# A change to a kernel

A Trainium2 kernel in raw Bass for eight cores. Each change is traced through the code before it is run; then its result is given, and at the end why.

## The inputs

From the reference program:

~~~python
kernel_name = 'mk_adaln_d1_jaxref_1024_7c2897'
def setup_inputs(seed: int = 0):
    np.random.seed(seed)
    _w = jnp.asarray
    def _L0_attn_setup():
        import jax, jax.numpy as jnp
        import numpy as np
        B, L, D = (4, 4096, 1024)
        NEG_BIG = -1e+30
        def log_g(x):
            return jnp.where(x >= 0.0, jnp.log(jax.nn.relu(x) + 0.5), -jax.nn.softplus(-x))
        key = jax.random.key(seed)
        ks = jax.random.split(key, 4)
        std = np.sqrt(2.0 / D)
        x = jax.random.normal(ks[0], (B, L, D), dtype=jnp.float32)
        W_f = jax.random.normal(ks[1], (D, D), dtype=jnp.float32) * std
        W_i = jax.random.normal(ks[2], (D, D), dtype=jnp.float32) * std
        W_h = jax.random.normal(ks[3], (D, D), dtype=jnp.float32) * std
        b_f = jnp.zeros((D,), dtype=jnp.float32)
        b_i = jnp.zeros((D,), dtype=jnp.float32)
        b_h = jnp.zeros((D,), dtype=jnp.float32)
        return {'x': x, 'W_f': W_f, 'b_f': b_f, 'W_i': W_i, 'b_i': b_i, 'W_h': W_h, 'b_h': b_h}
    _L0_attn_in = _L0_attn_setup()
    def _L0_ffn_setup():
        import jax, jax.numpy as jnp
        import numpy as np
        QB = 127.0
        EPS = 1e-05
        def _ste(x, q):
            return x + jax.lax.stop_gradient(q - x)
        def bitlinear(x, W, b):
            w_scale = jnp.clip(jnp.mean(jnp.abs(W)), EPS, None)
            Wq = _ste(W, jnp.clip(jnp.round(W / w_scale), -1.0, 1.0) * w_scale)
            x_scale = jnp.clip(jnp.max(jnp.abs(x), axis=-1, keepdims=True), EPS, None)
            xq = _ste(x, jnp.clip(jnp.round(x * (QB / x_scale)), -QB - 1.0, QB) * (x_scale / QB))
            return jnp.einsum('bnd,hd->bnh', xq, Wq) + b
        key = jax.random.key(seed)
        k0, k1, k2 = jax.random.split(key, 3)
        B, N, D = (8, 4096, 1024)
        H = int(D * 4.0)
        x = jax.random.normal(k0, (B, N, D), dtype=jnp.float32)
        W1 = jax.random.normal(k1, (H, D), dtype=jnp.float32) * 0.02
        b1 = jnp.zeros((H,), dtype=jnp.float32)
        W2 = jax.random.normal(k2, (D, H), dtype=jnp.float32) * 0.02
        b2 = jnp.zeros((D,), dtype=jnp.float32)
        return {'x': x, 'W1': W1, 'b1': b1, 'W2': W2, 'b2': b2}
    _L0_ffn_in = _L0_ffn_setup()
    _L0_c = _w((lambda *s: np.random.randn(*s).astype(np.float32) * 0.05)(8, 1024))
    _L0_wmod = _w((lambda *s: np.random.randn(*s).astype(np.float32) * 0.05)(1024, 6 * 1024) * (1024 ** -0.5))
    _d = {
        "L0_attn_x": _L0_attn_in["x"],
        "L0_attn_W_f": _L0_attn_in["W_f"],
        "L0_attn_b_f": _L0_attn_in["b_f"],
        "L0_attn_W_i": _L0_attn_in["W_i"],
        "L0_attn_b_i": _L0_attn_in["b_i"],
        "L0_attn_W_h": _L0_attn_in["W_h"],
        "L0_attn_b_h": _L0_attn_in["b_h"],
        "L0_ffn_W1": _L0_ffn_in["W1"],
        "L0_ffn_b1": _L0_ffn_in["b1"],
        "L0_ffn_W2": _L0_ffn_in["W2"],
        "L0_ffn_b2": _L0_ffn_in["b2"],
        "L0_c": _L0_c,
        "L0_wmod": _L0_wmod,
    }
    _x0 = _d["L0_attn_x"]
    _d["L0_attn_x"] = jax.random.normal(jax.random.fold_in(jax.random.key(seed), 1), (8, 2048, 1024), dtype=_x0.dtype)
    del _x0
    return _d
~~~

## The kernel

This version passes the check below. Parts that the changes do not touch are left out, as marked.

~~~python
import numpy as np
import concourse.bass as bass
import concourse.mybir as mybir
from concourse.bass_utils import run_bass_kernel_spmd
F32 = mybir.dt.float32
BF16 = mybir.dt.bfloat16
F16 = mybir.dt.float16
FP8 = mybir.dt.float8e4
U16 = mybir.dt.uint16
AF = mybir.ActivationFunctionType
ALU = mybir.AluOpType
AX = mybir.AxisListType
B, L, D, HID = 8, 2048, 1024, 4096
KC = D // 128
HC = HID // 128
NT = 512
T = L // NT
NP = HC // 2
RING = 12
PRE = 15
# ... lines 21 to 32 left out
def stream_jobs():
    jobs = [("mod", j) for j in range(PRE, 24)]
    n, m = 0, 24
    for half in range(2, 7):
        for c in ABS_PLAN[half]:
            if c == "m":
                jobs.append(("mod", m))
                m += 1
            else:
                jobs.append(("abs", 0, n))
# ... lines 43 to 58 stand in the diff
            s = n % 10
        elif n < t2:
            s = (n - t1) % 5
        else:
            s = (0, 1, 2, 3, 4, 10, 11)[(n - t2) % 7]
# ... lines 64 to 69 left out
def bank_users():
    users = [("st", 0, 0), ("st", 0, 1)]
    for q in range(4 * 2 * T):
        users += [("mix", q, gi) for gi in range(3)]
        t, e = q // 8, q % 8
        if e == (5 if t == 0 else 4) and t < 3:
# ... lines 76 to 89 stand in the diff
    nc = bass.Bass("TRN2", target_bir_lowering=False)
    def din(name, shape, dt=F32):
        return nc.dram_tensor(name, shape, dt, kind="ExternalInput").ap()
    xL = din("xL", [T, 128, KC * NT])
# ... lines 94 to 101 left out
    w2qd = nc.dram_tensor("w2qd", [KC, 128, HC * 128], FP8, kind="Internal").ap()
    def sb(name, shape, dt):
        return nc.alloc_sbuf_tensor(name, shape, dt).ap()
    X = sb("X", [128, T * KC * NT], BF16)
    HS = [sb("HS0", [128, KC * NT], BF16), sb("HS1", [128, KC * NT], BF16)]
    W1Q = sb("W1Q", [128, HC * 1024], FP8)
    RG = [sb("RG%d" % i, [128, 1024], F32) for i in range(5)]
    R = sb("R", [128, 44 * 1024], BF16)
# ... lines 110 to 114 left out
    MB = sb("MB", [128, NT], BF16)
    RB = sb("RB", [128, NT], BF16)
    MSQ = sb("MSQ", [128, NT], F32)
    B127 = sb("B127", [128, NT], BF16)
    BS1a = sb("BS1a", [128, NT], F32)
    SX = sb("SX", [128, 4 * NT], F32)
    LMX = sb("LMX", [128, 2 * NT], BF16)
# ... lines 122 to 126 left out
    GBW = sb("GBW", [128, KC], F32)
# ... lines 128 to 140 left out
    BS1 = [BS1a, SX[:, 0:NT]]
    BS2 = [SX[:, NT:2 * NT], SX[:, 2 * NT:3 * NT]]
    MC = MSQ[:, 0:256].bitcast(BF16)
    DGB = MSQ[:, 256:512].bitcast(BF16)
    SQ = W1Q[:, 24 * 1024:32 * 1024].bitcast(BF16)
    CBC = W1Q[:, 20 * 1024:24 * 1024].bitcast(F32)
    def kib(a, b):
        return R[:, a * 512:b * 512]
    def mw(e):
        return kib(6 * e, 6 * e + 6)
    G = [kib(48, 56).bitcast(F32), kib(56, 64).bitcast(F32)]
    S = [kib(64, 72).bitcast(F32), SX[:]]
    LT = [kib(72, 80).bitcast(F32), kib(80, 88).bitcast(F32)]
    PRM = [W1Q[:, i * 4096:(i + 1) * 4096].bitcast(F32) for i in range(5)]
    PRM += [kib(48 + 4 * i, 52 + 4 * i).bitcast(F32) for i in range(10)]
    H1 = [kib(0, 32), kib(32, 64)]
# ... lines 157 to 168 stand in the diff
    B1V, B2V = CPF[:, 24:56], CPF[:, 56:64]
    for col, val in ((64, EPS_LN), (65, -0.5), (66, -MAGIC), (67, 0.0)):
        nc.const_aps.register(F32, val, CPF[:, col:col + 1])
    def sem(name):
        return nc.alloc_semaphore(name)
    sCN = sem("consts")
    sON = sem("ones")
# ... lines 176 to 183 stand in the diff
    sSil = sem("silu_c")
    sCb = sem("c_copied")
    sMod = sem("mod_done")
# ... lines 187 to 190 left out
    sMn = sem("ln_mean")
    sVr = sem("ln_var")
    sRs = sem("ln_rstd")
# ... lines 194 to 199 left out
    sX2 = sem("x2")
    sAbA = sem("abs_act")
    sAbD = sem("abs_dve")
    sAsum = sem("abs_sum")
    sAmm = sem("abs_mm")
    sWsc = sem("w_scale")
    sTm = sem("tern_round")
    sTq = sem("tern_sign")
# ... lines 208 to 212 left out
    sBv = sem("scale_evac")
    sXq = sem("x_quant")
    sF1 = sem("ffn1_mm")
    sE1 = sem("ffn1_scale")
    sGe = sem("gelu")
    sHq = sem("h_quant")
    sF2 = sem("ffn2_mm")
    sO1 = sem("out_scale")
    sO2 = sem("out_add")
    def xt(t, k=None, n=1):
        o = t * KC * NT
        if k is None:
            return X[:, o:o + KC * NT]
        return X[:, o + k * NT:o + (k + n) * NT]
    def ch(buf, k, n=1):
        return buf[:, k * NT:(k + n) * NT]
    def wide(ap, n):
        return ap.rearrange("p (n c) -> p n c", n=n)
    def rep(ap, n):
        return ap.unsqueeze(1).to_broadcast([128, n, NT])
    def slot(s):
        return MODC[:, s * 8:(s + 1) * 8]
    def ring_slot(n):
        return RG[SLOT[n]]
    def ring_wait(E, n):
        E.wait_ge(sRing[SLOT[n]], 16 * SLOT_N[n])
    def item_abs(m, i):
        return job_index("abs", m, i)
    def item_tern(m, i):
        return job_index("tern", m, i)
    def wait_ring_free(E, n):
# ... lines 244 to 250 stand in the diff
        job = JOBS[p]
        if job[0] == "mod":
            E.wait_ge(sMod, job[1] + 1)
        elif job[0] == "tern":
            E.wait_ge(sTq, 32 * job[1] + job[2] + 1)
# ... lines 256 to 264 left out
    def bank(*user):
        return PS[bank_pos(*user) % 8]
    def wait_bank_free(E, *user):
# ... lines 268 to 273 left out
        elif u[0] == "st" and u[2] == 0:
            E.wait_ge(sMn, u[1] + 1)
        elif u[0] == "st":
            E.wait_ge(sVr, u[1] + 1)
        elif u[0] == "abs":
# ... lines 279 to 284 stand in the diff
            return wmodC[job[1]]
        return (w1T if job[1] == 0 else w2T)[job[2]]
    def sync_program(E):
        def load_item(n):
# ... lines 289 to 327 stand in the diff
        E.dma_start(out=wide(xt(0), KC), in_=wide(xL[0], KC)).then_inc(sX[0], 16)
        E.memset(ONB[:], 1.0)
        E.memset(ONF[:], 1.0).then_inc(sON, 1)
        E.wait_ge(sPr[5], 16)
        E.dma_start(out=mw(0), in_=wmx[0]).then_inc(sMW[0], 16)
        E.wait_ge(sPr[10], 16)
        E.dma_start(out=mw(1), in_=wmx[1]).then_inc(sMW[1], 16)
# ... lines 335 to 337 left out
        E.dma_start(out=wide(xt(1), KC), in_=wide(xL[1], KC)).then_inc(sX[1], 16)
        for e in range(4, KC):
            E.dma_start(out=mw(e), in_=wmx[e]).then_inc(sMW[e], 16)
        ring_wait(E, job_index("mod", 20))
        E.dma_start(out=wide(xt(2), KC), in_=wide(xL[2], KC)).then_inc(sX[2], 16)
        E.wait_ge(sMix, 3 * 10)
        E.dma_start(out=wide(xt(3), KC), in_=wide(xL[3], KC)).then_inc(sX[3], 16)
        def tern_round(m, i):
            n = item_tern(m, i)
            ring_wait(E, n)
            E.wait_ge(sWsc, m + 1)
            E.tensor_scalar(ring_slot(n), ring_slot(n), WSI[:, m:m + 1], MAGIC,
# ... lines 350 to 356 stand in the diff
            for i in range(4):
                tern_round(1, 4 * d + i)
            if d >= 1:
                store_w2q(d - 1)
        store_w2q(KC - 1)
    def tensor_program(E):
        def stats(n, src):
            slot_sq = SQ if n < 5 else HS[(n % 4) % 2]
            b0, b1 = (bank("st", n, 0), bank("st", n, 1)) if n < 5 else (PS[6], PS[7])
            if n < 5:
                wait_bank_free(E, "st", n, 0)
            for k in range(KC):
                E.matmul(b0[:, :], ONB[:], ch(src, k), start=(k == 0), stop=(k == KC - 1))
            if n < 5:
                wait_bank_free(E, "st", n, 1)
            E.wait_ge(sSq, 2 * n + 2)
            for k in range(KC):
                i = E.matmul(b1[:, :], ONB[:], ch(slot_sq, k), start=(k == 0),
                             stop=(k == KC - 1))
            i.then_inc(sSt, 1)
        def abs_sum(m):
            b = bank("abs") if m == 0 else PS[6]
            if m == 0:
                wait_bank_free(E, "abs")
            E.wait_ge(sAsum, m + 1)
            E.matmul(b[:, 0:1], ONF[:], ASUM[:, m:m + 1], start=True,
                     stop=True).then_inc(sAmm, 1)
        def max_transposes(c):
            t = bank("tp") if c == 0 else PS[6]
            if c == 0:
                wait_bank_free(E, "tp")
            E.wait_ge(sMc, c + 1)
            for b in range(4):
                i = E.matmul(t[:, b * 128:(b + 1) * 128], MC[:, b * 128:(b + 1) * 128],
                             IDB[:], start=True, stop=True)
            i.then_inc(sTp, 1)
        def scale_bcast(c):
            b0, b1 = (bank("bc", 0), bank("bc", 1)) if c == 0 else (PS[6], PS[7])
            if c == 0:
                wait_bank_free(E, "bc", 0)
                wait_bank_free(E, "bc", 1)
            E.wait_ge(sDg, c + 1)
            E.matmul(b0[:, :], ONB[:], DGB[:], start=True, stop=True)
            E.matmul(b1[:, :], ONF[:], DGF[c][:], start=True, stop=True).then_inc(sBc, 1)
        def mix_group(q):
# ... lines 402 to 404 left out
            for gi in range(3):
                wait_bank_free(E, "mix", q, gi)
                b = bank("mix", q, gi)
                for k in range(KC):
                    if e == 0 and gi == 0:
                        E.wait_ge(sHh, 8 * t + k + 1)
                    i = E.matmul(b[:, :],
                                 mw(e)[:, gi * 1024 + k * 128:gi * 1024 + (k + 1) * 128],
                                 ch(HS[t % 2], k), start=(k == 0), stop=(k == KC - 1))
                i.then_inc(sMix, 1)
        def ffn1_pair(t, p):
            g = NP * t + p
            bank = 2 * (g % 3)
            if g >= 3:
                E.wait_ge(sE1, g - 2)
# ... lines 420 to 427 stand in the diff
                E.wait_ge(sXq, 2 * (t + 1))
            for c in range(2):
                hc = 2 * p + c
                for k in range(KC):
                    i = E.matmul(PS[bank + c][:, :],
# ... lines 433 to 452 stand in the diff
        E.wait_ge(sX[0], 16)
        stats(0, xt(0))
        for q in range(8 * T):
            t, e = q // 8, q % 8
            mix_group(q)
            if e == (5 if t == 0 else 4) and t < 3:
                stats(t + 1, xt(t + 1))
# ... lines 460 to 469 stand in the diff
            if p == 1:
                E.wait_ge(sBv, 1)
                E.wait_ge(sX2, 16)
                stats(5, xt(1))
            if p == 9:
                E.wait_ge(sMn, 6)
                E.wait_ge(sVr, 6)
                max_transposes(1)
            if p == 12:
                scale_bcast(1)
        for p in range(NP):
            ffn1_pair(1, p)
            if p == 3:
                E.wait_ge(sBv, 2)
# ... lines 484 to 520 stand in the diff
        E.dma_start(out=IDF[:], in_=idn).then_inc(sCN, 16)
        E.wait_ge(sCN, 48)
        E.activation(CBC, CBC, AF.Silu).then_inc(sSil, 1)
        def squares(n, half, src):
            slot_sq = SQ if n < 5 else HS[(n % 4) % 2]
            if 1 <= n < 5:
                E.wait_ge(sSt, n)
            E.activation(ch(slot_sq, 4 * half, 4), src, AF.Square).then_inc(sSq, 1)
        def mean(n):
            E.wait_ge(sSt, n + 1)
            if n >= 1:
                E.wait_ge(sNa, n)
            b = bank("st", n, 0) if n < 5 else PS[6]
            E.activation(MB[:], b[:, :], AF.Identity, scale=1.0 / D)
            E.activation(MSQ[:], b[:, :], AF.Square, scale=1.0 / D).then_inc(sMn, 1)
        def rstd(n):
            E.wait_ge(sVr, n + 1)
            E.activation(MSQ[:], MSQ[:], AF.Ln, bias=EPS_LN).then_inc(sA, ca.up())
            E.wait_ge(sA, ca.n)
            E.activation(RB[:], MSQ[:], AF.Exp, scale=-0.5).then_inc(sRs, 1)
        def evac(q):
            h, e, i = q // 4, q % 8, q % 4
            if i == 0 and h >= 2:
                E.wait_ge(sX2, 4 * (h - 1))
            E.wait_ge(sMix, 3 * q + 1)
            E.activation(ch(S[h % 2], i), bank("mix", q, 0)[:, :], AF.Softplus, scale=-1.0,
                         bias=NBF[:, e:e + 1]).then_inc(sEvA, 1)
            E.wait_ge(sMix, 3 * q + 2)
            E.activation(ch(LT[h % 2], i), bank("mix", q, 1)[:, :], AF.Softplus, scale=-1.0,
                         bias=NBI[:, e:e + 1]).then_inc(sEvA, 1)
            E.wait_ge(sMix, 3 * q + 3)
            E.activation(ch(G[h % 2], i), bank("mix", q, 2)[:, :], AF.Identity,
                         bias=BHP[:, e:e + 1]).then_inc(sEvA, 1)
        def gate_sig(h):
            E.wait_ge(sD, h + 1)
            E.activation(S[h % 2], S[h % 2], AF.Sigmoid, scale=-1.0)
            E.activation(LT[h % 2], G[h % 2], AF.Sigmoid, bias=-0.5).then_inc(sTh, 1)
# ... lines 558 to 562 left out
        def tern_sign(m, i):
            n = item_tern(m, i)
            E.wait_ge(sTm, 32 * m + i + 1)
            if m == 0:
                if i == 20:
                    E.wait_ge(sCb, 1)
# ... lines 569 to 580 stand in the diff
            E.wait_ge(sBc, c + 1)
            b0, b1 = (bank("bc", 0), bank("bc", 1)) if c == 0 else (PS[6], PS[7])
            E.activation(b127, b0[:, :], AF.Identity)
            E.activation(bs[:], b1[:, :], AF.Identity).then_inc(sBv, 1)
        def gelu_pair(t, p):
            g = NP * t + p
# ... lines 587 to 593 stand in the diff
                E.activation(ch(H1[t % 2], hc), ch(ET[g % 2], c), AF.Gelu,
                             bias=B1V[:, hc:hc + 1]).then_inc(sGe, 1)
        E.wait_ge(sX[0], 16)
        squares(0, 0, xt(0, 0, 4))
        squares(0, 1, xt(0, 4, 4))
        mean(0)
        rstd(0)
        n_abs = 0
        n_tern = 0
        for h in range(2 * T):
            t, s = h // 2, h % 2
            for i in range(4):
                evac(4 * h + i)
                if t == 0 and s == 1 and i < 2:
                    if i == 0:
                        E.wait_ge(sX[1], 16)
                    squares(1, i, xt(1, 4 * i, 4))
                if t in (1, 2) and s == 0 and i in (0, 2):
                    if i == 0:
                        E.wait_ge(sX[t + 1], 16)
                    squares(t + 1, i // 2, xt(t + 1, 2 * i, 4))
                if h == 5 and i in (0, 2):
                    if i == 0:
                        E.wait_ge(sX2, 8)
# ... lines 618 to 627 stand in the diff
                    if h == 6:
                        rstd(4)
                    if h >= 1:
                        gate_sig(h - 1)
                    if 2 <= h < 7:
                        for r in range(ABS_PLAN[h].count("a")):
                            while ABS_KIND[n_abs] != "a":
# ... lines 635 to 646 stand in the diff
        E.wait_ge(sX2, 16)
        squares(5, 0, xt(1, 0, 4))
        squares(5, 1, xt(1, 4, 4))
        for p in range(NP):
            gelu_pair(0, p)
            if p < 10:
                tern_sign(0, 12 + 2 * p)
                tern_sign(0, 13 + 2 * p)
# ... lines 655 to 657 left out
            if p == 1:
                mean(5)
            if p == 2:
                rstd(5)
            if p == 11:
                scale_evac(1, BS1[1], B127X)
        for p in range(NP):
            gelu_pair(1, p)
            if p < 10:
                abs_item(1, 12 + 2 * p)
# ... lines 668 to 701 stand in the diff
        def small(i):
            i.then_inc(sV, q_.up())
        def settle():
# ... lines 705 to 710 left out
        def mod_col(j):
            if j < PRE:
                E.wait_ge(sPr[j], 16)
                w = PRM[j]
            else:
                ring_wait(E, job_index("mod", j))
                w = ring_slot(job_index("mod", j))
            c = CBG if j >= 40 else CBC
            E.scalar_tensor_tensor(w[:], w[:], 1.0, c, ALU.mult, ALU.mult,
                                   accum_out=MODC[:, j:j + 1]).then_inc(sMod, 1)
        def var(n):
            E.wait_ge(sMn, n + 1)
            b = bank("st", n, 1) if n < 5 else PS[7]
            E.scalar_tensor_tensor(MSQ[:], b[:, :], 1.0 / D, MSQ[:], ALU.mult,
                                   ALU.subtract).then_inc(sVr, 1)
        def norm_sub(n, half, src):
            buf = HS[(n % 4) % 2]
            E.wait_ge(sRs, n + 1)
            small(E.tensor_tensor(wide(ch(buf, 4 * half, 4), 4), wide(src, 4), rep(MB, 4),
                                  ALU.subtract))
        def norm_mul(n, half, last):
            buf = HS[(n % 4) % 2]
            settle()
            i = E.tensor_tensor(wide(ch(buf, 4 * half, 4), 4), wide(ch(buf, 4 * half, 4), 4),
# ... lines 735 to 739 left out
        def affine(n, k, mul, add, done):
            c = ch(HS[(n % 4) % 2], k)
            E.tensor_scalar(c, c, mul[:, k:k + 1], add[:, k:k + 1], ALU.mult,
                            ALU.add).then_inc(done, 1)
        def sign_floor(dst, src, extra):
            small(E.tensor_scalar(dst[:], src, 0.0, 2.0, ALU.is_ge, ALU.mult))
            small(E.tensor_scalar(TMPa[:], src, -1.0, None, ALU.mult))
            settle()
            small(E.tensor_scalar(dst[:], dst[:], -1.0, extra, ALU.add, ALU.mult))
# ... lines 749 to 761 left out
        def gate_scan(h):
# ... lines 763 to 768 left out
            if t < 3:
                settle()
                small(E.tensor_copy(KL[:, e:e + 4], wide(G[h % 2], 4)[:, :, NT - 1]))
        def gate_x2(h):
# ... lines 773 to 776 left out
            for i in range(4):
                x = xt(t, e + i)
                E.scalar_tensor_tensor(x, ch(G[h % 2], i), GAN[:, e + i:e + i + 1], x, ALU.mult,
                                       ALU.add).then_inc(sX2, 1)
# ... lines 781 to 785 left out
        def abs_total(m):
            if m == 0:
                wait_abs(E, m, ABS_KIND.rindex("d"))
                wait_abs(E, m, ABS_KIND.rindex("a"))
            else:
                wait_abs(E, m, 31)
            E.tensor_reduce(ASUM[:, m:m + 1], ABS[m][:], AX.X, ALU.add).then_inc(sAsum, 1)
        def w_scale(m):
            E.wait_ge(sAmm, m + 1)
            b = bank("abs") if m == 0 else PS[6]
            small(E.tensor_scalar(WSV[:, m:m + 1], b[:, 0:1], 1.0 / (HID * D), EPS_Q,
                                  ALU.mult, ALU.max))
            settle()
            E.reciprocal(WSI[:, m:m + 1], WSV[:, m:m + 1]).then_inc(sWsc, 1)
        mc_ = Count()
        def combine(c, mx):
            settle()
            if c >= 1:
                E.wait_ge(sTp, c)
                E.wait_ge(sBc, c)
            E.tensor_tensor(MC, mx[:, 0:NT], mx[:, NT:2 * NT], ALU.max).then_inc(sMc, mc_.up())
        def scales(c, m):
# ... lines 808 to 810 left out
            b = bank("tp") if c == 0 else PS[6]
# ... lines 812 to 826 left out
            E.tensor_tensor(wide(DGF[c], 4), IDF[:].unsqueeze(1).to_broadcast([128, 4, 128]),
# ... lines 828 to 835 left out
        def h2_norm(n, half):
            t = n - 4
            norm_sub(n, half, xt(t, 4 * half, 4))
            norm_mul(n, half, half == 1)
            if half == 0:
                settle()
            else:
                E.wait_ge(sNa, n + 1)
            for k in range(4 * half, 4 * half + 4):
                affine(n, k, CB1, slot(3), sH2)
        def magnitude(dst, src):
            small(E.tensor_scalar(dst.bitcast(U16), src.bitcast(U16), 0x7FFF, None,
                                  ALU.bitwise_and))
        def h2_max(n):
            buf = HS[(n % 4) % 2]
            tmp = SQ[:, 0:2 * NT] if n == 4 else AB
            E.wait_ge(sH2, 8 * (n - 3))
            E.wait_ge(sMc, mc_.n)
            settle()
            magnitude(LMX[:], ch(buf, 0, 2))
            for k in (2, 4, 6):
                settle()
                magnitude(tmp, ch(buf, k, 2))
                settle()
                small(E.tensor_tensor(LMX[:], LMX[:], tmp, ALU.max))
        def x_quant(t, c):
            E.wait_ge(sBv, c + 1)
            quant(HS[t % 2], 0, B127X, sXq)
            quant(HS[t % 2], 4, B127X, sXq)
        def ffn1_evac(t, p):
            g = NP * t + p
# ... lines 867 to 872 stand in the diff
            E.wait_ge(sGe, 2 * (NP * t + p + 1))
            settle()
            if p == 0:
                E.wait_ge(sMc, mc_.n)
            magnitude(MX if p == 0 else AB, ch(H1[t % 2], 2 * p, 2))
        def h_max(t, p):
            if p >= 1:
                settle()
                small(E.tensor_tensor(MX, MX, AB, ALU.max))
        def ffn1_step(t, p):
            if p >= 2:
                h_mag(t, p - 2)
            ffn1_evac(t, p)
            if p >= 2:
                h_max(t, p - 2)
        def ffn1_rest(t):
            for p in (NP - 2, NP - 1):
                h_mag(t, p)
                h_max(t, p)
        def h_quant(t, c, k):
# ... lines 893 to 905 stand in the diff
                                   ALU.add).then_inc(sO2, 1)
        def plan(h, lo, hi):
            d = sum(ABS_PLAN[k].count("a") + ABS_PLAN[k].count("d") for k in range(2, h))
            m = 24 + sum(ABS_PLAN[k].count("m") for k in range(2, h))
            for n, c in enumerate(ABS_PLAN[h]):
                if c == "m":
                    if lo <= n < hi:
                        mod_col(m)
# ... lines 914 to 918 left out
        def ln1_norm(n):
            for half in range(2):
                norm_sub(n, half, xt(n, 4 * half, 4))
                norm_mul(n, half, half == 1)
                if half == 0:
                    settle()
                else:
                    E.wait_ge(sNa, n + 1)
                for k in range(4 * half, 4 * half + 4):
                    affine(n, k, CA1, slot(0), sHh)
        E.wait_ge(sSil, 1)
        for j in range(6):
            mod_col(j)
        var(0)
        for j in range(6, 9):
            mod_col(j)
        for half in range(2):
            norm_sub(0, half, xt(0, 4 * half, 4))
            norm_mul(0, half, half == 1)
        for j in range(9, 16):
            mod_col(j)
# ... lines 940 to 944 left out
            affine(0, k, CA1, slot(0), sHh)
        for h in range(1, 2 * T):
# ... lines 947 to 956 stand in the diff
                sign_floor(GAN, slot(2), -1.0)
                E.tensor_tensor(GAN[:], GAN[:], TMPa[:], ALU.mult).then_inc(sGa, 1)
                gate_x2(0)
            elif h < 6:
                if s == 1:
                    var(t + 1)
                    plan(h, 0, 1)
                    ln1_norm(t + 1)
# ... lines 965 to 978 left out
            elif h == 6:
                var(4)
                plan(6, 0, 2)
                h2_norm(4, 0)
                h2_norm(4, 1)
                gate_v(5)
# ... lines 985 to 1000 stand in the diff
            ffn1_step(0, p)
            if p == 2:
                var(5)
            if p == 3:
                h2_norm(5, 0)
            if p == 4:
                h2_norm(5, 1)
            if p == 5:
                h2_max(5)
                combine(1, LMX)
# ... lines 1011 to 1016 left out
            if p == 9:
                scales(1, 0)
            if p == 10:
                gate_x2(7)
            if p == 12:
                x_quant(1, 1)
        ffn1_rest(0)
        combine(2, MX)
        for p in range(NP):
            ffn1_step(1, p)
            if p == 3:
# ... lines 1028 to 1040 stand in the diff
        small(E.tensor_tensor(GB[:], GB[:], TMPa[:], ALU.mult))
        settle()
# ... lines 1043 to 1084 stand in the diff
        block.scalar(scalar_program)
        block.tensor(tensor_program)
        block.gpsimd(gpsimd_program)
    return nc
_NC_CACHE = None
def kernel(L0_attn_x, L0_attn_W_f, L0_attn_b_f, L0_attn_W_i, L0_attn_b_i,
# ... lines 1091 to 1121 left out
    def cols(v, n):
        return v.reshape(n, 128).T
    constv = np.broadcast_to(np.array([EPS_LN, 1.0, -MAGIC, 0.0], np.float32), (128, 4))
    in_maps = []
    for b in range(B):
        m = dict(shared)
        m["xL"] = np.ascontiguousarray(
            x[b].T.reshape(KC, 128, T, NT).transpose(2, 1, 0, 3).reshape(T, 128, KC * NT))
# ... lines 1130 to 1138 left out
    for b in range(B):
        oi = np.asarray(res.results[b]["out_img"], dtype=np.float32)
        outs.append(np.ascontiguousarray(oi.reshape(D, L).T))
    return np.stack(outs, axis=0)
~~~

## The check

Each version is built for the chip and then run in the instruction-level simulator with its race detector on. The run must end, and the outputs must be finite and agree with the reference within bounds. A version can fail by a data race, a semaphore race, a deadlock, NaN or inf, wrong values, a read of memory that it has not written, or a refusal by the build. The simulator fills memory that was never written with NaN and refuses most reads of bytes that still belong to an earlier tile.

## Change 1, to the kernel above

~~~diff
--- before.py
+++ after.py
@@ -43,16 +43,15 @@
                 n += 1
     jobs += [("tern", 0, i) for i in range(32)]
     jobs += [("abs", 1, i) for i in range(32)]
-    jobs += [("tern", 1, i) for i in range(4)]
-    for i in range(8):
-        jobs += [("mod", 40 + i), ("tern", 1, 4 + i)]
-    jobs += [("tern", 1, i) for i in range(12, 32)]
+    jobs += [("tern", 1, i) for i in range(8)]
+    jobs += [("mod", 40 + i) for i in range(8)]
+    jobs += [("tern", 1, i) for i in range(8, 32)]
     return jobs
 JOBS = stream_jobs()
 def job_index(kind, *args):
     return JOBS.index((kind,) + args)
 def slot_table():
-    t1, t2 = job_index("tern", 0, 0), job_index("tern", 1, 0)
+    t1, t2 = job_index("tern", 0, 0), job_index("mod", 40)
     slots, count, prev, last = [], [], [], {}
     for n in range(len(JOBS)):
         if n < t1:
@@ -76,14 +75,16 @@
             users += [("st", t + 1, 0), ("st", t + 1, 1)]
         if q == 8 * 2 + 7:
             users += [("st", 4, 0), ("st", 4, 1)]
-        if q == 8 * 3 + 3:
+        if q == 8 * 3 + 6:
             users += [("abs",)]
-        if q == 8 * 3 + 6:
-            users += [("tp",)]
         if q == 8 * 3 + 7:
-            users += [("bc", 0), ("bc", 1)]
+            users += [("tp",), ("bc", 0), ("bc", 1)]
     return users
 USERS = bank_users()
+def ffn2_order():
+    return [(2 * ph + t, 4 * half + d) for ph in range(2) for half in range(2)
+            for t in range(2) for d in range(4)]
+F2ORDER = ffn2_order()
 def bank_pos(*user):
     return USERS.index(user)
 def build_nc():
@@ -157,12 +158,13 @@
     ET = [kib(64, 68).bitcast(F32), kib(68, 72).bitcast(F32)]
     MX, AB = kib(72, 74), kib(74, 76)
     OT = [kib(76, 78).bitcast(F32), kib(78, 80).bitcast(F32)]
-    W2S = [kib(80, 84).bitcast(FP8), kib(84, 88).bitcast(FP8)]
+    W2S = [kib(80, 84).bitcast(FP8), kib(84, 88).bitcast(FP8),
+           kib(64, 68).bitcast(FP8), kib(68, 72).bitcast(FP8)]
     CBG = kib(76, 80).bitcast(F32)
     B127X = LMX[:, 0:NT]
     RG += [W1Q[:, i * 4096:(i + 1) * 4096].bitcast(F32) for i in range(5)]
-    RG += ET
-    DGF = [kib(72, 74).bitcast(F32)] + [SX[:, 3 * NT:4 * NT]] * 7
+    RG += [HS[1][:, 0:2048].bitcast(F32), HS[1][:, 2048:4096].bitcast(F32)]
+    DGF = [SQ[:, 2 * NT:4 * NT].bitcast(F32)] + [SX[:, 3 * NT:4 * NT]] * 7
     PSALL = nc.alloc_psum_tensor("PS", [128, 8 * NT], F32).ap()
     PS = [PSALL[:, i * NT:(i + 1) * NT] for i in range(8)]
     BFV, BIV, BHV = CPF[:, 0:8], CPF[:, 8:16], CPF[:, 16:24]
@@ -176,8 +178,8 @@
     sX = [sem("x_tile%d" % t) for t in range(T)]
     sMW = [sem("mw%d" % e) for e in range(KC)]
     sRing = [sem("ring%d" % i) for i in range(RING)]
-    sWs = [sem("w2q_store%d" % i) for i in range(2)]
-    sWl = [sem("w2q_load%d" % i) for i in range(2)]
+    sWs = [sem("w2q_store%d" % i) for i in range(4)]
+    sWl = [sem("w2q_load%d" % i) for i in range(4)]
     sOD = [sem("out_dma%d" % i) for i in range(2)]
     sV = sem("dve_chain")
     sA = sem("act_chain")
@@ -244,7 +246,7 @@
         p = SLOT_PREV[n]
         if p is None:
             if SLOT[n] >= 10:
-                E.wait_ge(sGe, 64)
+                E.wait_ge(sF1, 2 * NP)
             elif SLOT[n] >= 5:
                 E.wait_ge(sMod, PRE)
             return
@@ -279,6 +281,8 @@
             E.wait_ge(sWsc, 1)
         elif u[0] == "tp":
             E.wait_ge(sDg, 1)
+    def ffn2_bank(n):
+        return PS[(n + 4) % 6 if n < 16 else (n - 14) % 6]
     def job_source(n):
         job = JOBS[n]
         if job[0] == "mod":
@@ -289,39 +293,40 @@
             wait_ring_free(E, n)
             E.dma_start(out=ring_slot(n), in_=job_source(n)).then_inc(sRing[SLOT[n]], 16)
         def store_out(n):
-            t, d = n // KC, n % KC
+            t, d = F2ORDER[n]
             E.wait_ge(sO2, n + 1)
             E.dma_start(out=out_img[d][:, t * NT:(t + 1) * NT],
                         in_=OT[n % 2]).then_inc(sOD[n % 2], 16)
-        def load_w2q(n):
-            d = n % KC
-            E.wait_ge(sF2, n - 1)
-            E.wait_ge(sWs[d % 2], 16 * (KC // 2))
-            E.dma_start(out=W2S[n % 2], in_=w2qd[d]).then_inc(sWl[n % 2], 16)
+        def load_w2q(d):
+            E.wait_ge(sF2, 13 + d if d < 4 else 17 + d)
+            if d in (2, 3):
+                E.wait_ge(sGe, 128)
+            E.wait_ge(sWs[d % 4], 16 * (1 + d // 4))
+            E.dma_start(out=W2S[d % 4], in_=w2qd[d]).then_inc(sWl[d % 4], 16)
         E.dma_start(out=CBC, in_=cB).then_inc(sCN, 16)
         for j in range(PRE):
             E.dma_start(out=PRM[j], in_=wmodC[j]).then_inc(sPr[j], 16)
-        t2 = item_tern(1, 0)
-        for n in range(t2):
+        for n in range(item_tern(1, 23)):
             if JOBS[n] == ("mod", 16):
                 E.wait_ge(sMW[6], 16)
             load_item(n)
-        n = t2
-        for d in range(KC):
-            while n < len(JOBS) and (JOBS[n][0] == "mod" or JOBS[n][2] < 4 * (d + 1)):
-                load_item(n)
-                n += 1
-            if d >= 2:
-                store_out(d - 2)
-        store_out(KC - 2)
-        load_w2q(KC)
-        store_out(KC - 1)
-        for n in range(KC + 1, T * KC):
-            load_w2q(n)
-            if n >= KC + 2:
-                store_out(n - 2)
-        store_out(T * KC - 2)
-        store_out(T * KC - 1)
+        for n in range(4):
+            store_out(n)
+        for i in range(23, 32):
+            load_item(item_tern(1, i))
+            if i in (25, 29):
+                store_out(4 + i // 29)
+        for n in range(6, 16):
+            store_out(n)
+        for d in range(4):
+            load_w2q(d)
+        for n in range(16, 20):
+            store_out(n)
+        for n in range(20, 24):
+            load_w2q(n - 16)
+            store_out(n)
+        for n in range(24, 32):
+            store_out(n)
         E.wait_ge(sOD[0], 16 * (T * KC // 2))
         E.wait_ge(sOD[1], 16 * (T * KC // 2))
     def gpsimd_program(E):
@@ -350,7 +355,7 @@
                             ALU.mult, ALU.add).then_inc(sTm, 1)
         def store_w2q(d):
             E.wait_ge(sTq, 32 + 4 * (d + 1))
-            E.dma_start(out=w2qd[d], in_=W2S[d % 2]).then_inc(sWs[d % 2], 16)
+            E.dma_start(out=w2qd[d], in_=W2S[d % 4]).then_inc(sWs[d % 4], 16)
         for i in range(32):
             tern_round(0, i)
         for d in range(KC):
@@ -420,8 +425,8 @@
             else:
                 E.wait_ge(sEvA, 96)
                 E.wait_ge(sBv, 1)
-            if bank == 4 and t >= 2:
-                E.wait_ge(sO1, 8 * (t - 1))
+            if t == 2 and p < 3:
+                E.wait_ge(sO1, (14, 16, 12)[p])
             if t == 0:
                 E.wait_ge(sTq, 2 * p + 2)
             if p == 0:
@@ -433,20 +438,20 @@
                                  W1Q[:, hc * 1024 + k * 128:hc * 1024 + (k + 1) * 128],
                                  ch(HS[t % 2], k), start=(k == 0), stop=(k == KC - 1))
             i.then_inc(sF1, 1)
-        def ffn2_group(t, d):
-            n = KC * t + d
-            if n >= 2:
-                E.wait_ge(sO1, n - 1)
-            if d < 2 and t < 3:
-                E.wait_ge(sE1, (30, 48, 63)[t])
-            if t == 0:
+        def ffn2_group(n):
+            t, d = F2ORDER[n]
+            if n % 16 < 6:
+                E.wait_ge(sE1, 32 * (n // 16) + 30 + n % 16 // 2)
+            else:
+                E.wait_ge(sO1, n - 5)
+            if n < 16:
                 E.wait_ge(sTq, 32 + 4 * (d + 1))
             else:
-                E.wait_ge(sWl[n % 2], 16 * ((n - KC) // 2 + 1))
+                E.wait_ge(sWl[d % 4], 16 * (1 + d // 4))
             for kc in range(HC):
                 if d == 0 and kc % 4 == 0:
                     E.wait_ge(sHq, 8 * t + kc // 4 + 1)
-                i = E.matmul(PS[4 + n % 2][:, :], W2S[n % 2][:, kc * 128:(kc + 1) * 128],
+                i = E.matmul(ffn2_bank(n)[:, :], W2S[d % 4][:, kc * 128:(kc + 1) * 128],
                              ch(H1[t % 2], kc), start=(kc == 0), stop=(kc == HC - 1))
             i.then_inc(sF2, 1)
         E.wait_ge(sON, 1)
@@ -460,10 +465,9 @@
             if q == 23:
                 E.wait_ge(sX2, 8)
                 stats(4, xt(0))
-            if q == 27:
+            if q == 30:
                 abs_sum(0)
-            if q == 30:
-                max_transposes(0)
+        max_transposes(0)
         scale_bcast(0)
         for p in range(NP):
             ffn1_pair(0, p)
@@ -484,37 +488,52 @@
                 max_transposes(2)
             if p == 6:
                 scale_bcast(2)
-        E.wait_ge(sBv, 3)
-        abs_sum(1)
-        E.wait_ge(sWsc, 2)
-        E.wait_ge(sX2, 24)
-        stats(6, xt(2))
-        for t in range(T):
-            for d in range(KC):
-                ffn2_group(t, d)
-                if t < 2 and d == 0:
-                    E.wait_ge(sMn, 7 + t)
-                    E.wait_ge(sVr, 7 + t)
-                    max_transposes(3 + 2 * t)
-                if t < 2 and d == 1:
-                    scale_bcast(3 + 2 * t)
-                if t < 2 and d == 3:
-                    E.wait_ge(sBv, 4 + 2 * t)
-                    max_transposes(4 + 2 * t)
-                if t < 2 and d == 4:
-                    scale_bcast(4 + 2 * t)
-                if t == 2 and d == 0:
-                    E.wait_ge(sBv, 7)
-                    max_transposes(7)
-                if t == 2 and d == 1:
-                    scale_bcast(7)
-            if t < 2:
-                for p in range(NP):
-                    ffn1_pair(t + 2, p)
-                    if t == 0 and p == 12:
-                        E.wait_ge(sBv, 5)
-                        E.wait_ge(sX2, 32)
-                        stats(7, xt(3))
+            if p == 12:
+                E.wait_ge(sBv, 3)
+                abs_sum(1)
+        for n in range(16):
+            ffn2_group(n)
+            if n == 0:
+                E.wait_ge(sWsc, 2)
+                max_transposes(3)
+            if n == 1:
+                scale_bcast(3)
+            if n == 3:
+                E.wait_ge(sBv, 4)
+                E.wait_ge(sX2, 24)
+                stats(6, xt(2))
+            if n == 7:
+                E.wait_ge(sMn, 7)
+                E.wait_ge(sVr, 7)
+                max_transposes(4)
+            if n == 8:
+                scale_bcast(4)
+            if n == 10:
+                E.wait_ge(sBv, 5)
+                E.wait_ge(sX2, 32)
+                stats(7, xt(3))
+            if n == 14:
+                E.wait_ge(sMn, 8)
+                E.wait_ge(sVr, 8)
+                max_transposes(5)
+            if n == 15:
+                scale_bcast(5)
+        for p in range(NP):
+            ffn1_pair(2, p)
+        for p in range(NP):
+            ffn1_pair(3, p)
+            if p == 3:
+                E.wait_ge(sBv, 6)
+                max_transposes(6)
+            if p == 6:
+                scale_bcast(6)
+        for n in range(16, 32):
+            ffn2_group(n)
+            if n == 16:
+                E.wait_ge(sBv, 7)
+                max_transposes(7)
+            if n == 17:
+                scale_bcast(7)
     def scalar_program(E):
         ca = Count()
         E.dma_start(out=CPF[:], in_=cpack).then_inc(sCN, 16)
@@ -569,12 +588,14 @@
                 dst = W1Q[:, i * 1024:(i + 1) * 1024]
             else:
                 d = i // 4
-                dst = W2S[d % 2][:, (i % 4) * 1024:(i % 4 + 1) * 1024]
+                dst = W2S[d % 4][:, (i % 4) * 1024:(i % 4 + 1) * 1024]
                 if i % 4 == 0:
                     E.wait_ge(sX2, 32)
                     if d >= 2:
-                        E.wait_ge(sF2, d - 1)
-                        E.wait_ge(sWs[d % 2], 16 * (d // 2))
+                        E.wait_ge(sGe, 64)
+                    if d >= 4:
+                        E.wait_ge(sF2, d + 1)
+                        E.wait_ge(sWs[d % 4], 16)
             E.activation(dst, ring_slot(n), AF.Sign, bias=-MAGIC,
                          saturate=False).then_inc(sTq, 1)
         def scale_evac(c, bs, b127):
@@ -587,7 +608,7 @@
             if p == 0 and t == 1:
                 E.wait_ge(sX2, 32)
             if p == 0 and t >= 2:
-                E.wait_ge(sF2, 8 * (t - 1))
+                E.wait_ge(sF2, 12 if t == 2 else 16)
             E.wait_ge(sE1, g + 1)
             for c in range(2):
                 hc = 2 * p + c
@@ -618,10 +639,10 @@
                     squares(4, i // 2, xt(0, 2 * i, 4))
                 if h == 6 and i == 0:
                     mean(4)
-                if h == 1 and i == 2:
-                    mean(1)
-                    rstd(1)
-                if i == 1:
+                if i == 1 and h < 7:
+                    if h == 1:
+                        mean(1)
+                        rstd(1)
                     if t in (1, 2) and s == 1:
                         mean(t + 1)
                         rstd(t + 1)
@@ -635,12 +656,12 @@
                                 n_abs += 1
                             abs_item(0, n_abs)
                             n_abs += 1
-                    if h == 7:
-                        for n in range(4):
-                            tern_sign(0, n)
+        gate_sig(6)
+        for n in range(4):
+            tern_sign(0, n)
+        scale_evac(0, BS1[0], B127X)
         for n in range(4, 8):
             tern_sign(0, n)
-        scale_evac(0, BS1[0], B127X)
         gate_sig(7)
         for n in range(8, 12):
             tern_sign(0, n)
@@ -668,34 +689,35 @@
                 abs_item(1, 13 + 2 * p)
             if p == 5:
                 scale_evac(2, BS2[0], B127[:])
-            if p in (11, 12):
-                if p == 11:
-                    E.wait_ge(sX2, 24)
-                squares(6, p - 11, xt(2, 4 * (p - 11), 4))
-        tern_sign(1, 0)
-        tern_sign(1, 1)
+            if p >= 14:
+                tern_sign(1, 2 * (p - 14))
+                tern_sign(1, 2 * (p - 14) + 1)
+        for n in range(4, 12):
+            tern_sign(1, n)
+        scale_evac(3, BS2[1], B127[:])
+        for n in range(12, 16):
+            tern_sign(1, n)
+        E.wait_ge(sX2, 24)
+        squares(6, 0, xt(2, 0, 4))
+        squares(6, 1, xt(2, 4, 4))
         mean(6)
-        tern_sign(1, 2)
-        tern_sign(1, 3)
         rstd(6)
-        for d in range(1, KC):
-            for i in range(4):
-                tern_sign(1, 4 * d + i)
-                if d == 2 and i == 1:
-                    scale_evac(3, BS2[1], B127[:])
-                if d == 5 and i == 1:
-                    scale_evac(4, BS1[0], B127X)
+        for n in range(16, 32):
+            tern_sign(1, n)
+        scale_evac(4, BS1[0], B127X)
+        E.wait_ge(sTq, 64)
+        E.wait_ge(sX2, 32)
+        squares(7, 0, xt(3, 0, 4))
+        squares(7, 1, xt(3, 4, 4))
+        mean(7)
+        rstd(7)
+        scale_evac(5, BS1[1], B127X)
         for p in range(NP):
             gelu_pair(2, p)
-            if p in (7, 8):
-                squares(7, p - 7, xt(3, 4 * (p - 7), 4))
-            if p == 13:
-                mean(7)
-        rstd(7)
-        scale_evac(5, BS2[0], B127[:])
-        scale_evac(6, BS1[1], B127X)
         for p in range(NP):
             gelu_pair(3, p)
+            if p == 5:
+                scale_evac(6, BS2[0], B127[:])
         scale_evac(7, BS2[1], B127[:])
     def vector_program(E):
         q_ = Count()
@@ -867,6 +889,9 @@
             E.wait_ge(sF1, g + 1)
             if g >= 2:
                 E.wait_ge(sGe, 2 * (g - 1))
+            if g in (32, 33):
+                E.wait_ge(sF2, 16)
+                E.wait_ge(sWs[g % 2 + 2], 32)
             E.tensor_tensor(wide(ET[g % 2], 2), wide(PSALL[:, 1024 * (g % 3):1024 * (g % 3) + 1024], 2),
                             rep(BS1[t % 2], 2), ALU.mult).then_inc(sE1, 1)
         def h_mag(t, p):
@@ -893,13 +918,13 @@
             if k == 0:
                 E.wait_ge(sBv, c + 1)
             quant(H1[t % 2], 4 * k, B127, sHq)
-        def out_evac(t, d):
-            n = KC * t + d
+        def out_evac(n):
+            t, d = F2ORDER[n]
             o = OT[n % 2]
             E.wait_ge(sF2, n + 1)
             if n >= 2:
                 E.wait_ge(sOD[n % 2], 16 * (n // 2))
-            E.scalar_tensor_tensor(o, PS[4 + n % 2][:, :], GBW[:, d:d + 1], BS2[t % 2][:],
+            E.scalar_tensor_tensor(o, ffn2_bank(n)[:, :], GBW[:, d:d + 1], BS2[t % 2][:],
                                    ALU.mult, ALU.mult).then_inc(sO1, 1)
             E.wait_ge(sO1, n + 1)
             E.scalar_tensor_tensor(o, xt(t, d), B2G[:, d:d + 1], o, ALU.add,
@@ -947,10 +972,10 @@
             t, s = h // 2, h % 2
             gate_sub(h - 1)
             if h == 1:
+                var(1)
+                ln1_norm(1)
                 gate_v(0)
                 gate_scan(0)
-                var(1)
-                ln1_norm(1)
                 for j in range(16, 24):
                     mod_col(j)
                 E.wait_ge(sMod, 24)
@@ -985,16 +1010,16 @@
                 gate_scan(5)
                 gate_x2(5)
                 plan(6, 2, 10)
+                h2_max(4)
+                combine(0, LMX)
                 abs_total(0)
             else:
-                h2_max(4)
                 w_scale(0)
-                combine(0, LMX)
+                scales(0, 0)
+                x_quant(0, 0)
                 gate_v(6)
                 E.tensor_copy(CBG, CBC).then_inc(sCb, 1)
-                scales(0, 0)
                 gate_sub(7)
-                x_quant(0, 0)
         gate_scan(6)
         settle()
         for p in range(NP):
@@ -1028,13 +1053,16 @@
                 scales(2, 1)
             if 7 <= p < 15:
                 h_quant(0, 2, p - 7)
-        abs_total(1)
+            if p == 11:
+                abs_total(1)
+            if p == 13:
+                w_scale(1)
         ffn1_rest(1)
-        w_scale(1)
-        var(6)
-        E.wait_ge(sRs, 7)
         combine(3, MX)
-        for j in range(40, 48):
+        for j in range(40, 44):
+            mod_col(j)
+        scales(3, 1)
+        for j in range(44, 48):
             mod_col(j)
         E.wait_ge(sMod, 48)
         sign_floor(GB, slot(5), 1.0)
@@ -1043,42 +1071,52 @@
         small(E.tensor_tensor(B2G[:], GB[:], B2V, ALU.mult))
         small(E.tensor_scalar(GBW[:], GB[:], WSV[:, 1:2], None, ALU.mult))
         settle()
-        for t in range(T):
-            for d in range(KC):
-                if t < 2 and d == 1:
-                    scales(3 + 2 * t, 1)
-                if t < 2 and d == 4:
-                    scales(4 + 2 * t, 0)
-                if t == 2 and d == 1:
-                    scales(7, 1)
-                out_evac(t, d)
-                if t < 2 and d == 0:
-                    h2_norm(6 + t, 0)
-                if t < 2 and d == 1:
-                    h2_norm(6 + t, 1)
-                if t < 2 and d == 2:
-                    h2_max(6 + t)
-                    combine(4 + 2 * t, LMX)
-                if t < 2 and d in (3, 4, 5):
-                    h_quant(t + 1, 3 + 2 * t, d - 3)
-                if t < 2 and d == 6:
-                    x_quant(2 + t, 4 + 2 * t)
-                if t < 2 and d == 7:
-                    h_quant(t + 1, 3 + 2 * t, 3)
-                if t == 2 and 2 <= d < 6:
-                    h_quant(3, 7, 2 * d - 4)
-                    h_quant(3, 7, 2 * d - 3)
-            if t < 2:
-                for p in range(NP):
-                    ffn1_step(t + 2, p)
-                    if p in (3, 5, 7, 9):
-                        h_quant(t + 1, 3 + 2 * t, 4 + (p - 3) // 2)
-                    if t == 0 and p == 14:
-                        var(7)
-                ffn1_rest(t + 2)
-                if t == 0:
-                    E.wait_ge(sRs, 8)
-                combine(5 + 2 * t, MX)
+        for n in range(16):
+            if n < 4:
+                h_quant(1, 3, 2 * n)
+                h_quant(1, 3, 2 * n + 1)
+            if n == 4:
+                var(6)
+            out_evac(n)
+            if n in (4, 5):
+                h2_norm(6, n - 4)
+            if n == 6:
+                h2_max(6)
+                combine(4, LMX)
+            if n == 7:
+                scales(4, 0)
+            if n == 9:
+                x_quant(2, 4)
+            if n == 10:
+                var(7)
+            if n in (11, 12):
+                h2_norm(7, n - 11)
+            if n == 13:
+                h2_max(7)
+                combine(5, LMX)
+            if n == 14:
+                scales(5, 0)
+        for p in range(NP):
+            ffn1_step(2, p)
+            if p == 1:
+                x_quant(3, 5)
+        ffn1_rest(2)
+        combine(6, MX)
+        for p in range(NP):
+            ffn1_step(3, p)
+            if p == 3:
+                scales(6, 1)
+            if 7 <= p < 15:
+                h_quant(2, 6, p - 7)
+        ffn1_rest(3)
+        combine(7, MX)
+        for n in range(16, 32):
+            if n == 17:
+                scales(7, 1)
+            out_evac(n)
+            if 17 <= n < 21:
+                h_quant(3, 7, 2 * (n - 17))
+                h_quant(3, 7, 2 * (n - 17) + 1)
     with nc.Block() as block:
         block.sync(sync_program)
         block.vector(vector_program)
~~~

### Trace

1. Hunks in order.
- `stream_jobs`, `slot_table`: `mod` 40–47 move behind `tern(1,7)`; `t2` is now `job_index("mod", 40)`.
- `bank_users`: `abs` after q=30; `tp` and both `bc` after q=31.
- `F2ORDER`: FFN2 runs in two phases of 16 groups.
- Buffers: `W2S` grows to four, the new two over `ET` (kib 64–72); ring slots 10 and 11 move into `HS[1]`; `DGF[0]` moves into `SQ`.
- `sWs`, `sWl`: four each.
- `wait_ring_free`: slots 10, 11 wait `sF1`.
- `ffn2_bank`: banks 0–5.
- Sync: new load and store order, new waits in `load_w2q`.
- GpSimd: stores from `W2S[d % 4]`.
- Tensor, scalar, vector: FFN2 waits, order of statistics, `gate_sig`, scales, quantisation, `ET` waits.

2. Ring slots. `n - t1` runs 0..71 before `t2`, so `mod` 40 takes slot 0 after `tern(1,6)` (offset 70), `mod` 42 slot 2 after `tern(1,3)`, `mod` 45 and 46 slots 10 and 11. Is `HS[1]` free then? The wait `sF1 >= 2 * NP` = 32 covers tiles 0 and 1 of FFN1, its last reader. The next writer is `squares(7)`, behind `E.wait_ge(sTq, 64)`; every slot held by a mod is reloaded for a later tern, so the mod reads are ordered too. No overlap.

3. `DGF[0]` is `SQ` columns 1024–2047, `W1Q` bytes 26–28 KiB. `h2_max(4)` uses columns 0–1023. `tern_sign(0,26)` and `(0,27)` overwrite `DGF[0]` only at gelu p=7, after `scale_evac(0)`, which waited for `sBc`. `stats(4)` has read `SQ` before, through `mean(4)`. Closed.

4. Half 7. Could the new order deadlock? Vector: `gate_sub(6)`, then `w_scale(0)` needs `sAmm`, from PE after q=30; `abs_total(0)` ran in half 6. `scales(0,0)` needs the transposes after q=31. Scalar evacuates 28–31 without waiting on half 7's vector work (`sX2 >= 24` comes from `gate_x2(5)` in half 6). `x_quant(0,0)` waits `sBv` 1, which scalar gives after `gate_sig(6)` (`sD` 7) and four ternary items. No cycle. `mean(1)` and `rstd(1)` at i=1 of half 1 precede vector's `gate_v(0)`, as the swapped `var(1)` needs.

5. FFN2 banks. Phase 0: n=0,1 use banks 4,5, last written by g=29, wait `sE1` 30; n=2,3 use 0,1 (g=30, wait 31); n=4,5 use 2,3 (wait 32). From n=6, bank of n equals that of n-6, and `sO1 >= n - 5` covers it. FFN1 tile 2: g=32 has banks 4,5, last n=12,13, wait 14; g=33 has 0,1, n=14,15, wait 16; g=34 has 2,3, n=10,11, wait 12. Phase 1: n=16 uses bank 2, g=61, wait 62; n=20 uses bank 0, g=63, wait 64; n=22 returns to bank 2 behind `sO1` 17. All match.

6. Banks 6 and 7. `abs_sum(1)` follows `sBv` 3; `max_transposes(3)` follows `sWsc` 2; `stats(6)` follows `sBv` 4; `max_transposes(4)` follows `sMn`, `sVr` 7; `stats(7)` follows `sBv` 5; `max_transposes(5)` follows `sMn`, `sVr` 8; `max_transposes(6)` and `(7)` follow `sBv` 6 and 7. Each earlier reader is covered.

7. Progress of phase 0. Sync loads through `tern(1,22)`, whose slot 1 was held by `tern(1,15)`. Scalar reaches item 15 without an output store: item 11 needs `mod` 44, which follows `scales(3,1)`, which needs PE group 0 only. Then PE groups 0–3 run (`sTq` 36..48), `stats(6)` follows n=3, vector's `var(6)` comes at n=4. `out_evac(2)` needs `store_out(0)`, which sync has reached. `tern(1,26)` follows `store_out(4)`, `tern(1,30)` follows `store_out(5)`; vector reaches n=5 after `rstd(6)`, which precedes item 16. `stats(7)` after n=10 needs `squares(7)`, behind all ternary items; group 10 needs `sTq` 60 and no statistics of tile 3. No cycle appears.

8. Ternary writes into `W2S`. Items with d=2,3 wait `sGe` 64, so `ET` is idle. For d=4, the buffer was read by n=0 and n=4 (`sF2 >= 5`) and by store 0 (`sWs[0] >= 16`). d=7: n=3 and n=7, `sF2 >= 8`. Both kinds of reader are covered. g=32,33 write `ET` after `sF2` 16 and `sWs[g % 2 + 2] >= 32`: stores 2 and 6, or 3 and 7. Covered as well.

9. Reloads in sync. Are all readers of `W2S[0]` finished when `load_w2q(0)` writes it? Two reads remain of the d=4 content: PE groups 8 and 12, and the GpSimd DMA of `store_w2q(4)`, `E.dma_start(out=w2qd[d], in_=W2S[d % 4]).then_inc(sWs[d % 4], 16)`. `sF2 >= 13 + 0` covers the groups. The store wait is `E.wait_ge(sWs[d % 4], 16 * (1 + d // 4))`, which for d=0 is 16. Store 0 alone supplies that; store 4 brings `sWs[0]` to 32. The removed wait was `16 * (KC // 2)` = 64, all four stores of a slot under the old numbering; the corresponding value now would be 32.

10. Does another path order store 4's completion before the reload? Sync has waited on `sO2` up to 16, on the semaphores that show a ring slot free (`sMod`, `sTq`, `sF1` and those of the abs items), and on `sF2`. Vector in n<16 waits on no `sWs`; PE waits on none; scalar waits `sWs[d % 4] >= 16` only, before items 16, 20, 24 and 28. Store 4's issue is chained: GpSimd issues it before rounding items 24–27, which later groups need. Its completion is not. The Trainium skill's DMA page says that a DMA's data is known to be done only by its full completion increment, and that placement on a queue is no substitute. Here the two DMAs even come from different engines, GpSimd and SP.

11. The same for d=1: `load_w2q(1)` waits `sF2` 14 and `sWs[1] >= 16`, while store 5 reads `W2S[1]` and completes at 32. For d=2,3 the added `sGe >= 128` helps: gelu 128 follows `ffn1_evac` of g=32,33, which waited `sWs[2]`, `sWs[3]` at 32. So slots 2 and 3 are ordered, slots 0 and 1 are not. The later loads d=4..7 wait 32, too late for this overwrite.

12. Could `sWs[0] >= 16` be a semaphore race? Store 4 is issued only after `sTq` 52, and item 16 waited `sWs[0] >= 16` first, so the first sixteen increments are store 0's. Not that class.

13. Remaining. `H1[0]` is last read by n=11, and gelu tile 2 waits `sF2` 12; tile 3 waits 16. `scale_evac(6)` at p=5 needs `scale_bcast(6)` after PE pair 6, which needs only `sE1` 52 (p=3) and vector's scales at p=3. `BS2[0]` is rewritten after tile 0's outputs, through `sDg` 7.

14. Weighing. Counts, banks and progress hold; the one hole is the overwrite of `W2S[0]` and `W2S[1]` by DMA while stores 4 and 5 may still read them. In timing the stores probably finish long before, so values would likely be right, but nothing orders the accesses, and a race detector should report them. The forecast is a data race.

Verdict before the run: it fails with a data race (chance of passing: 12 in 100).

### Result

The version failed with a data race.

~~~text
RaceCondition: Single-core race (core 0)
WRITE(R) without proper synchronization with prior op READ(R) that updates w2q_store0 to 32, but this WRITE only waited on w2q_store0 >= 16. Both are SDMA packets (numbered per (queue, engine) ring, over the whole run, in the order their producers registered them): prior is packets on SWDGE queue 0 (qPoolDynamic) engines 0,1,2,3,4,5,6,7,8,9,10,11,12,13,14,15 (#16 on engine 0); current is packets on HWDGE queue of SP (qSPDynamicHW) engines 0,1,2,3,4,5,6,7,8,9,10,11,12,13,14,15 (#193 on engine 0): different DMA queues, and nothing but a waited semaphore orders packets across queues. Remedy: wait [cut]
Prior Instruction I-6320 :  PL DMACopy out=[dt.float8e4@w2qd_set+2097152:[[4096, 128], [1, 4096]]] in=[dt.float8e4@R_set+81920:[[90112, 128], [1, 4096]]] queue=qPoolDynamic mode=Copy oob_is_err=True cce_op=AluOpType.bypass single_packet=False ant_dge_precooked=False  update:S[w2q_store0]+=16
Current Instruction I-414 :  SP DMACopy out=[dt.float8e4@R_set+81920:[[90112, 128], [1, 4096]]] in=[dt.float8e4@w2qd_set:[[4096, 128], [1, 4096]]] queue=qSPDynamicHW mode=Copy oob_is_err=True cce_op=AluOpType.bypass single_packet=False ant_dge_precooked=True  update:S[w2q_load0]+=16
~~~

## Trying a fix

Steps 9 to 11 found this: I-6320 is `store_w2q(4)`, whose read raises w2q_store0 to 32; I-414 is `load_w2q(0)`, which waits 16. The load must wait for 32 whatever `d` is, which also mends `d` = 1. The message is cut after "Remedy: wait".

~~~diff
--- before.py
+++ after.py
@@ -302,5 +302,5 @@
             if d in (2, 3):
                 E.wait_ge(sGe, 128)
-            E.wait_ge(sWs[d % 4], 16 * (1 + d // 4))
+            E.wait_ge(sWs[d % 4], 32)
             E.dma_start(out=W2S[d % 4], in_=w2qd[d]).then_inc(sWl[d % 4], 16)
         E.dma_start(out=CBC, in_=cB).then_inc(sCN, 16)
~~~

At 32, both stores of a buffer have completed, so no GpSimd read remains when SP overwrites it, and `w2qd[d]` is written. Each `sWs` gains exactly 32, from stores `d` and `d + 4`, and all are issued without needing a reload, so no deadlock arises. The `sF2` waits still cover the matmul reads. The risk is a second fault elsewhere in this large reordering, behind the first report. Chance of passing: 85 in 100.

The patched version deadlocked.

~~~text
DeadlockException: Deadlock detected!
simulate(): machine quiescent with 5 timeline(s) still parked — deadlock:
  Core 0: PE waits for DVE, DVE waits for PE.
  Core 0: PE is stuck at I-5738 (EventSemaphore, just before kernel.py:454): h_quant (Sem186) is 30 and must be >= 31. DVE I-1899 (TensorScalarPtr, kernel.py:857) would add 1, but comes 7 instructions after I-1892, where DVE is stuck; 1 more instruction would add to it.
  Core 0: DVE is stuck at I-1892 (EventSemaphore, just before kernel.py:927): ffn2_mm (Sem187) is 20 and must be >= 21. PE I-5747 (Matmult, kernel.py:454) would add 1, but comes 9 instructions after I-5738, where PE is stuck; 11 more instructions would add to it.
[cut]
~~~

### A second try, on top of the first

The race is gone, and an independent fault that it hid now shows. Group 20 is tile 3, `d` = 0. At `kc` = 24 PE waits for `sHq` 8 * 3 + 6 + 1 = 31, I-5738. In `vector_program` the change puts two `h_quant(3, 7, ...)` calls after each of `out_evac(17)` to `out_evac(20)`. Before `out_evac(20)` the count is thus 24 + 6 = 30. That call waits for `sF2` 21, I-1892, which only the end of group 20 gives; the last two increments stand behind it. The message is cut after these. Phase 0 has its calls before `out_evac(n)`, all eight before `out_evac(4)`. Phase 1 needs the same order: all eight before `out_evac(20)`. Moving the pairs ahead of their `out_evac(n)` supplies it and leaves them behind `scales(7, 1)`.

~~~diff
--- before.py
+++ after.py
@@ -1114,8 +1114,8 @@
             if n == 17:
                 scales(7, 1)
-            out_evac(n)
             if 17 <= n < 21:
                 h_quant(3, 7, 2 * (n - 17))
                 h_quant(3, 7, 2 * (n - 17) + 1)
+            out_evac(n)
     with nc.Block() as block:
         block.sync(sync_program)
~~~

`sHq` reaches 32 before VectorE waits for group 20. The new risk is a cycle at n = 17: `h_quant` waits for `sBv` 8, from `scale_bcast(7)` after group 17. Groups 16 to 21 wait for no `sO1`, only for `sE1`, loads and `sHq`, so PE gets there. Group 22 needs `sO1` 17, given by `out_evac(16)`; reloads 4 to 7 then follow `sF2` 21 to 24. A later race could still appear, but the rest of the tail closes. Chance of passing: 87 in 100.

The patched version passed the check.

The run confirms the order of `h_quant` before `out_evac(20)`; the patched version was not run on a chip. Both hunks cure their faults. The second orders more than the fault needed: only the pair at n = 20 had to move, and `out_evac(17)` to `(19)` now stand behind their pairs too. "The load must wait for 32 whatever `d` is" asks too much: for d=2, 3 `sGe` 128 already orders the stores, as step 11 found.

## Why change 1 failed

The rule that decides the race is the Trainium skill's DMA page: only the full completion increment says that a transfer has finished. In the passing kernel `16 * (KC // 2)` = 64 waited for all four stores of a slot. A chip could therefore store torn weights in `w2qd[4]` (not run).

The second rule is that an engine may not wait for a group's result before it has issued all of its own work that the group waits for. The passing kernel quantised tile 3 between d=2 and d=5 of tile 2, before any `out_evac` of tile 3. Without that order vector and tensor would wait on each other for ever on a chip too (not run).

The trace in hindsight. The forecast was right, by the right cause: step 9 found that 16 is met by store 0 alone, and step 10 that nothing else orders store 4's completion.

Step 14 is false: "Counts, banks and progress hold; the one hole is the overwrite". Progress fails in phase 1, as the run of the first try shows. Step 7 traced phase 0 only, and step 13 did not reach the loop over n = 16 to 31.

The result settles `W2S[0]`. The pair in `W2S[1]`, found in step 11, has the same form but is not named by any message; the patched version covers it with the same wait.

To carry over. When a DMA buffer rotation changes depth, recount each reload's wait against the last store that reads the buffer, not only the store that produced the data. When matmul groups are reordered, check that every quantised piece a group waits for is issued before the same engine waits for that group's result.
